# A change to a kernel

A Trainium2 kernel in Tile. Each change is traced through the code before it is run; then its result is given, and at the end why.

## The inputs

The reference program's inputs, by name, type and shape:

~~~text
L0_attn_x: float32 [16, 512, 128]
L0_attn_Wq: float32 [128, 128]
L0_attn_bq: float32 [128]
L0_attn_Wk: float32 [128, 128]
L0_attn_bk: float32 [128]
L0_attn_Wv: float32 [128, 128]
L0_attn_bv: float32 [128]
L0_attn_Wo: float32 [128, 128]
L0_attn_bo: float32 [128]
L0_ffn_gate_w: float32 [8, 128]
L0_ffn_w1: float32 [8, 512, 128]
L0_ffn_w2: float32 [8, 128, 512]
L0_ffn_w3: float32 [8, 512, 128]
~~~

## The kernel

This version passes the check below.

~~~python
import math
from contextlib import ExitStack
import concourse.bass as bass
import concourse.tile as tile
from concourse import mybir
from concourse._compat import with_exitstack
from concourse.masks import make_identity
F32 = mybir.dt.float32
F32R = mybir.dt.float32r
BF16 = mybir.dt.bfloat16
AF = mybir.ActivationFunctionType
ALU = mybir.AluOpType
AX = mybir.AxisListType
P = 128
NHEADS = 16
DK = 8
NG = 4
HR = 32
NPC = 3
HV = 32
GROUPS = (3, 4, 4, 3, 2)
SPG = max(GROUPS)
BIG = 3.0e38
LEAD = 20
LN_EPS = 1e-5
DEN_MIN = 1e-9
JITTER2 = 0.02
@with_exitstack
def post_ln_layer(
    ctx: ExitStack,
    tc: tile.TileContext,
    x: bass.AP,
    wqT: bass.AP,
    bq: bass.AP,
    wkT: bass.AP,
    bk: bass.AP,
    wvT: bass.AP,
    bv: bass.AP,
    woT: bass.AP,
    bo: bass.AP,
    gateT: bass.AP,
    w1T: bass.AP,
    w2T: bass.AP,
    w3T: bass.AP,
    out: bass.AP,
):
    nc = tc.nc
    B, L, D = x.shape
    E, F = w1T.shape[1], w1T.shape[2]
    NT = L // P
    NFC = F // P
    SCALE = 1.0 / math.sqrt(DK)
    assert D == P and L == 512 and NT == 4
    const = ctx.enter_context(tc.tile_pool(name="const", bufs=1))
    work = ctx.enter_context(tc.tile_pool(name="work", bufs=2))
    small = ctx.enter_context(tc.tile_pool(name="small", bufs=2))
    ps = ctx.enter_context(tc.tile_pool(name="ps", bufs=1, space=bass.MemoryType.PSUM))
    group = ctx.enter_context(tc.tile_pool(name="group", bufs=3))
    dram = ctx.enter_context(tc.tile_pool(name="dram", bufs=2, space=bass.MemoryType.DRAM))
    banks = ps.tile([P, 8, 512], F32, name="banks")
    SCORES, MAXIMA, HIDDEN, ELSE, AV = 0, 2, 4, 6, 7
    freed = {k: 0 for k in range(AV)}
    held = []
    shared = [True]
    dealt = [0]
    def age(*ks):
        return min(dealt[0] - freed[k] if k in freed else -1 for k in ks)
    def take(k):
        del freed[k]
        return k
    def release(*ks):
        for k in ks:
            assert k not in freed
            freed[k] = dealt[0]
    def take_pair(home):
        if shared[0] and (home != HIDDEN or AV in freed):
            home = max((SCORES, MAXIMA, HIDDEN), key=lambda k: age(k, k + 1))
        k = home
        return take(k), take(k + 1)
    def pair(ks):
        return banks[:, ks[0] : ks[1] + 1, :]
    def one(dtype=F32):
        def worth(k):
            return age(k, k ^ 1) - 800 if k < ELSE else min(age(k), 800)
        k = max((k for k in sorted(freed) if shared[0] or k >= ELSE), key=worth)
        held.append(take(k))
        bank = banks[:, k, :]
        return bank if dtype == F32 else bank.bitcast(dtype)
    def mm(out, lhsT, rhs, start=True, stop=True):
        nc.tensor.matmul(out, lhsT, rhs, start=start, stop=stop)
        dealt[0] += 2 * rhs.shape[-1]
    class Counted:
        ISSUE = 150
        walked = 0
        def __getattr__(self, name):
            op = getattr(nc.vector, name)
            def counted(*args, **kwargs):
                wide = max(a[:].free_size() for a in args if hasattr(a, "shape"))
                self.walked += wide + self.ISSUE
                return op(*args, **kwargs)
            return counted
    dve = Counted()
    def turned(out, src, identity):
        nc.tensor.transpose(out, src, identity)
        dealt[0] += P
    ident = const.tile([P, P], F32, name="ident")
    make_identity(nc, ident)
    xts = {}
    def load_x(b):
        xt = work.tile([P, NT, D], F32, tag="xt", name=f"xt{b}", bufs=3)
        nc.sync.dma_start(xt, x[b].rearrange("(p t) d -> p t d", t=NT))
        xts[b] = xt
    load_x(0)
    dense = const.tile([P, 4, D], F32, name="dense")
    for i, w in enumerate((wqT, wkT, wvT, woT)):
        nc.sync.dma_start(dense[:, i, :], w)
    gate = const.tile([P, E], F32, name="gate")
    nc.sync.dma_start(gate, gateT)
    bvb = const.tile([P, D], F32, name="bvb")
    nc.sync.dma_start(bvb, bv.partition_broadcast(P))
    bob = const.tile([P, D], F32, name="bob")
    nc.sync.dma_start(bob, bo.partition_broadcast(P))
    bqk = const.tile([P, 2], F32, name="bqk")
    for i, bias in enumerate((bq, bk)):
        nc.sync.dma_start(bqk[:, i : i + 1], bias.rearrange("(d o) -> d o", o=1))
    NOPS = 3
    qts, kts, mts = [], [], []
    for i in range(NOPS):
        qts.append(const.tile([P, 2, L], F32R, name=f"qt{i}"))
        kts.append(const.tile([P, 2, L], F32R, name=f"kt{i}"))
        mts.append(const.tile([P, 2, L], BF16, name=f"mt{i}"))
    ones_b = const.tile([P, P], BF16, name="ones_b")
    nc.gpsimd.memset(ones_b, 1.0)
    ident_b = const.tile([P, P], BF16, name="ident_b")
    dve.tensor_copy(ident_b, ident)
    keymask = const.tile([P, 1], F32, name="keymask")
    dve.memset(keymask, 1.0)
    dve.memset(keymask[0:1, :], 0.0)
    vaugs = []
    for i in range(2):
        va = const.tile([P, NT, NHEADS, HV], F32, name=f"vaug{i}")
        nc.gpsimd.memset(va, 0.0)
        nc.gpsimd.memset(va[:, :, :, 16:18], 2.0)
        dve.tensor_scalar(
            va[:, 0, :, 17:18], va[:, 0, :, 17:18], keymask, None, ALU.mult
        )
        vaugs.append(va)
    revidx = const.tile([P, E], F32, name="revidx")
    for e in range(E):
        dve.memset(revidx[:, e : e + 1], float(E - e))
    mhalf = const.tile([P, NT], F32, name="mhalf")
    dve.memset(mhalf, -0.5)
    WROW = 2 * F + NFC * D
    wcat = dram.tile([E * P, WROW], F32, name="wcat")
    def concat_weights():
        rows = wcat.rearrange("(e p) c -> p e c", p=P)
        nc.sync.dma_start(rows[:, :, 0:F], w1T)
        nc.sync.dma_start(rows[:, :, F : 2 * F], w3T)
        nc.sync.dma_start(rows[:, :, 2 * F : WROW], w2T.rearrange("p e c d -> p e (c d)"))
    def tiles_of(cap):
        return 2 * cap // P + E - 1
    CAP = SPG * L
    JT = CAP // P
    KT = tiles_of(CAP)
    before = const.tile([P, P], F32, name="before")
    nc.gpsimd.memset(before, 1.0)
    nc.gpsimd.affine_select(
        before, before, pattern=[[1, P]], compare_op=ALU.is_gt, fill=0.0, base=0,
        channel_multiplier=-1,
    )
    zeros = const.tile([P, 512], F32, name="zeros")
    nc.gpsimd.memset(zeros, 0.0)
    ones = const.tile([P, P], F32, name="ones")
    nc.gpsimd.memset(ones, 1.0)
    ones8 = const.tile([P, E], F32, name="ones8")
    dve.memset(ones8, 1.0)
    zero8 = const.tile([P, E], F32, name="zero8")
    dve.memset(zero8, 0.0)
    edge = const.tile([P, JT], F32, name="edge")
    for j in range(JT):
        dve.memset(edge[:, j : j + 1], float(j * P))
    kidx = const.tile([P, KT], F32, name="kidx")
    for k in range(KT):
        dve.memset(kidx[:, k : k + 1], float(k))
    pidx_i = const.tile([P, 1], mybir.dt.int32, name="pidx_i")
    nc.gpsimd.iota(pidx_i, pattern=[[0, 1]], base=0, channel_multiplier=1)
    pidx = const.tile([P, 1], F32, name="pidx")
    dve.tensor_copy(pidx, pidx_i)
    def transposed(dst, src_tiles):
        for t, s in enumerate(src_tiles):
            turned(dst[:, t * P : (t + 1) * P], s, ident)
    def layernorm(dst, z, tag):
        st = small.tile([P, NT, 6], F32, tag="lnst", name=f"lnst{tag}")
        mv = small.tile([P, NT, 2], F32, tag="lnmv", name=f"lnmv{tag}")
        for t in range(NT):
            dve.bn_stats(st[:, t, :], z[:, t, :])
            if t % 2 == 1:
                yield None
        for t in range(NT):
            dve.bn_aggr(mv[:, t, :], st[:, t, :])
        rs = small.tile([P, NT], F32, tag="lnrs", name=f"lnrs{tag}")
        dve.tensor_scalar_add(rs, mv[:, :, 1], LN_EPS)
        nc.gpsimd.tensor_tensor(rs, rs, mhalf, ALU.pow)
        yield None
        yield None
        off = small.tile([P, NT], F32, tag="lnoff", name=f"lnoff{tag}")
        dve.scalar_tensor_tensor(off, mv[:, :, 0], -1.0, rs, ALU.mult, ALU.mult)
        for t in range(NT):
            nc.scalar.activation(
                dst[:, t, :], z[:, t, :], AF.Identity, bias=off[:, t : t + 1],
                scale=rs[:, t : t + 1],
            )
    ONE = "one"
    PAIR = "pair"
    TURN = "turn"
    NOW = "now"
    SCORE = 680
    qkrows, xTs, vas, xbs, nms, oTs = {}, {}, {}, {}, {}, {}
    def project(b):
        xt = xts[b]
        yield ONE
        pt = one()
        transposed(pt, [xt[:, t, :] for t in range(NT)])
        xT = work.tile([P, L], F32, tag="xT", name=f"xT{b}", bufs=3)
        nc.scalar.copy(xT, pt)
        xTs[b] = xT
        qkrows[b] = [
            dram.tile([NHEADS, HR, L], F32, tag=f"{n}row", name=f"{n}row{b}") for n in "qk"
        ]
        for i, rows in enumerate(qkrows[b]):
            yield ONE
            qk = one()
            mm(qk, dense[:, i, :], xT)
            hi = work.tile([P, L], F32R, tag=f"hi{i}", name=f"hi{i}_{b}", bufs=1)
            nc.scalar.activation(hi, qk, AF.Identity, bias=bqk[:, i : i + 1])
            lo = work.tile([P, L], F32R, tag=f"lo{i}", name=f"lo{i}_{b}", bufs=1)
            dve.scalar_tensor_tensor(
                lo, qk, bqk[:, i : i + 1], hi.bitcast(F32), ALU.add, ALU.subtract
            )
            for r, src in enumerate(((hi, lo, lo, hi), (hi, lo, hi, lo))[i]):
                nc.sync.dma_start(rows[:, DK * r : DK * r + DK, :], src.bitcast(F32))
    def values(b):
        yield ONE
        xt, xT = xts.pop(b), xTs.pop(b)
        xb = work.tile([P, NT, D], F32, tag="xb", name=f"xb{b}", bufs=3)
        nc.gpsimd.tensor_tensor(
            xb, xt, bob.unsqueeze(1).to_broadcast([P, NT, D]), ALU.add
        )
        va = vaugs[b % 2]
        pv = one()
        for t in range(NT):
            mm(pv[:, t * D : (t + 1) * D], xT[:, t * P : (t + 1) * P], dense[:, 2, :])
        dve.tensor_tensor(
            va[:, :, :, 0:DK],
            pv.rearrange("p (t h d) -> p t h d", t=NT, d=DK),
            bvb.rearrange("p (h d) -> p h d", d=DK).unsqueeze(1).to_broadcast([P, NT, NHEADS, DK]),
            ALU.add,
        )
        nc.gpsimd.tensor_copy(va[:, 1:NT, :, DK : 2 * DK], va[:, 1:NT, :, 0:DK])
        dve.tensor_scalar(
            va[:, 0, :, DK : 2 * DK], va[:, 0, :, 0:DK], keymask, None, ALU.mult
        )
        xbs[b], vas[b] = xb, va
    def operands(b, half):
        return tuple(o[(2 * b + half) % NOPS] for o in (qts, kts, mts))
    def load_operands(b, half):
        for o, rows in zip(operands(b, half), qkrows[b]):
            nc.sync.dma_start(
                o.bitcast(F32),
                rows[8 * half : 8 * half + 8, :, :].rearrange("(s j) r l -> (j r) s l", j=4),
            )
    def maxima(b, n):
        half, s, t, m = n // 16, n // 8 % 2, n // 2 % 4, 1 - n % 2
        qt, kt, _ = operands(b, half)
        if n % 16 == 0:
            nms[b, half] = small.tile([P, NT, 2, 4], F32, tag="nm", name=f"nm{b}_{half}")
        ks = take_pair(MAXIMA)
        pm = pair(ks)
        for u in range(2):
            at = slice(HR * (2 * m + u), HR * (2 * m + u + 1))
            nc.tensor.matmul(
                pm[:, u, :], qt[at, s, t * P : (t + 1) * P], kt[at, s, :], start=True, stop=True
            )
        dealt[0] += SCORE // 2
        return ks, nms[b, half][:, t, s, 2 * m : 2 * m + 2]
    def reduce_maxima(ks, nm):
        dve.tensor_reduce(nm, pair(ks), AX.X, ALU.max, negate=True)
        release(*ks)
    def put_maxima(b, half):
        yield NOW
        nm = nms.pop((b, half)).rearrange("p t s j -> p t j s")
        pc = small.tile([P, NT, 4, NPC, 2], BF16, tag="pc", name=f"pc{b}_{half}")
        for r in range(NPC):
            dve.tensor_copy(pc[:, :, :, r, :], nm)
            if r < NPC - 1:
                rest = small.tile([P, NT, 4, 2], F32, tag="rest", name=f"rest{b}_{half}_{r}")
                dve.tensor_tensor(rest, nm, pc[:, :, :, r, :], ALU.subtract)
                nm = rest
        yield ONE
        n = 8 * NPC
        pm = one(BF16)
        for t in range(NT):
            turned(
                pm[0:n, t * P : (t + 1) * P],
                pc[:, t, :, :, :].rearrange("p j r s -> p (j r s)"), ident_b,
            )
        mT = work.tile([n, L], BF16, tag="mT", name=f"mT{b}_{half}", bufs=1)
        nc.scalar.copy(mT, pm[0:n, 0:L])
        mt = operands(b, half)[2]
        for j in range(4):
            nc.sync.dma_start(
                mt[HR * j : HR * j + NPC, :, :], mT[2 * NPC * j : 2 * NPC * (j + 1), :]
            )
    exs = {}
    def scores(b, n):
        g, c, m = n // 8, n // 2 % 4, n % 2
        qt, kt, mt = operands(b, g // 2)
        ks = take_pair(SCORES)
        pc = pair(ks)
        for first in (True, False):
            for u in range(2):
                at = HR * (2 * m + u)
                if first:
                    nc.tensor.matmul(
                        pc[:, u, :], ones_b[at : at + NPC, :], mt[at : at + NPC, g % 2, :],
                        start=True, stop=False,
                    )
                else:
                    nc.tensor.matmul(
                        pc[:, u, :], kt[at : at + HR, g % 2, c * P : (c + 1) * P],
                        qt[at : at + HR, g % 2, :], start=False, stop=True,
                    )
            if first:
                yield
        dealt[0] += SCORE // 2
        yield ks
    def exponentials(b, n, ks):
        ex = work.tile([P, 2, L], F32, tag="ex", name=f"ex{b}_{n}", bufs=4)
        nc.scalar.activation(ex, pair(ks), AF.Exp, scale=SCALE)
        release(*ks)
        exs[b, n] = ex
    def weighted(b, n):
        g, c = n // 8, n // 2 % 4
        av, ex = banks[:, AV, :], (exs.pop((b, n)), exs.pop((b, n + 1)))
        for j in range(4):
            nc.tensor.matmul(
                av[32 * j : 32 * j + 32, :], vas[b][:, c, 4 * g + j, :], ex[j // 2][:, j % 2, :],
                start=(c == 0), stop=(c == NT - 1),
            )
        dealt[0] += 2 * L
        if c == NT - 1:
            oT = work.tile([P, L], F32, tag="oT", name=f"oT{b}_{g}", bufs=5)
            nc.scalar.copy(oT, av)
            oTs[b, g] = oT
    def after_attention(b, grp):
        at = work.tile([P, NT, D], F32, tag="at", name=f"at{b}", bufs=1)
        aw = work.tile([P, NT, NHEADS, 18], F32, tag="aw", name=f"aw{b}", bufs=1)
        for t in range(NT):
            yield ONE
            po = one()
            transposed(po, [oTs[b, g][:, t * P : (t + 1) * P] for g in range(NG)])
            nc.scalar.copy(aw[:, t, :, :], po.rearrange("p (h r) -> p h r", r=HV)[:, :, 0:18])
        yield None
        n = NT * NHEADS
        heads = aw.rearrange("p t h r -> p (t h) r")
        dve.scalar_tensor_tensor(
            heads[:, :, 17], heads[:, :, 16], DEN_MIN, heads[:, :, 17], ALU.mult, ALU.max
        )
        den = small.tile([P, n, 2], F32, tag="den", name=f"den{b}")
        dve.reciprocal(den, heads[:, :, 16:18])
        yield None
        both = work.tile([P, n, 2, DK], F32, tag="both", name=f"both{b}", bufs=1)
        dve.tensor_tensor(
            both,
            heads[:, :, 0:16].rearrange("p h (s d) -> p h s d", d=DK),
            den.unsqueeze(3).to_broadcast([P, n, 2, DK]),
            ALU.mult,
        )
        nc.gpsimd.tensor_tensor(
            at.rearrange("p t (h d) -> p (t h) d", d=DK), both[:, :, 0, :], both[:, :, 1, :], ALU.add
        )
        yield None
        yield ONE
        pa = one()
        transposed(pa, [at[:, t, :] for t in range(NT)])
        aT = work.tile([P, L], F32, tag="aT", name=f"aT{b}", bufs=1)
        nc.scalar.copy(aT, pa)
        yield ONE
        pa = one()
        for t in range(NT):
            mm(pa[:, t * D : (t + 1) * D], aT[:, t * P : (t + 1) * P], dense[:, 3, :])
        z = work.tile([P, NT, D], F32, tag="z", name=f"z{b}")
        dve.tensor_tensor(
            z, pa.rearrange("p (t d) -> p t d", d=D), xbs.pop(b), ALU.add
        )
        yield None
        x1 = work.tile([P, NT, D], F32, tag="x1", name=f"x1_{b}")
        yield from layernorm(x1, z, f"a{b}")
        nc.sync.dma_start(grp.x1[b - grp.first], x1.rearrange("p t d -> p (t d)"))
        yield ONE
        px = one()
        transposed(px, [x1[:, t, :] for t in range(NT)])
        x1T = work.tile([P, L], F32, tag="x1T", name=f"x1T{b}", bufs=1)
        nc.scalar.copy(x1T, px)
        yield from route(b, x1, x1T, grp)
        if b == grp.first + grp.size - 1:
            yield None
            yield from plan(grp)
            ready.append(grp)
    class Group:
        def __init__(self, g):
            self.g, self.size, self.first = g, GROUPS[g], sum(GROUPS[:g])
            self.cap = self.size * L
            self.tiles = tiles_of(self.cap)
            self.puts = f"puts{g}"
            self.xg = xgs[g % 2][0 : E * self.cap, :]
            self.yg = dram.tile([KT * P, D], F32, tag="yg", name=f"yg{g}")[0 : self.tiles * P, :]
            self.x1 = dram.tile([SPG, P, NT * D], F32, tag="x1d", name=f"x1d{g}", bufs=3)
            self.wts = group.tile([P, SPG, 2, NT], F32, tag="wts", name=f"wts{g}")
            self.rank = group.tile([P, SPG, 2, NT], F32, tag="rk", name=f"rk{g}")
            self.oh = group.tile([P, SPG, 2 * NT, E], F32, tag="oh", name=f"oh{g}")
            self.count = zero8
            self.last = False
    xgs = []
    for i in range(2):
        xgs.append(dram.tile([E * CAP, D], F32, name=f"xg{i}", bufs=1))
    CLEARS = 8
    def clear(i, part):
        rows = E * CAP // CLEARS
        wide = rows * D // P
        nc.sync.dma_start(
            xgs[i][part * rows : (part + 1) * rows, :]
            .rearrange("(p r) d -> p (r d)", p=P).rearrange("p (n c) -> p n c", c=512),
            zeros.unsqueeze(1).to_broadcast([P, wide // 512, 512]),
        )
    def route(b, x1, x1T, grp):
        i = b - grp.first
        yield ONE
        pg = one()
        for t in range(NT):
            mm(pg[:, t * E : (t + 1) * E], x1T[:, t * P : (t + 1) * P], gate)
        lg = small.tile([P, 2, NT, E], F32, tag="lg", name=f"lg{b}")
        nc.scalar.copy(lg[:, 0, :, :], pg[:, 0 : NT * E].rearrange("p (t e) -> p t e", e=E))
        mx = small.tile([P, 2, NT], F32, tag="mx", name=f"mx{b}")
        oh = grp.oh[:, i, :, :].rearrange("p (s t) e -> p s t e", s=2)
        ix = small.tile([P, 2, NT], F32, tag="ix", name=f"ix{b}")
        wide = [P, NT, E]
        for s in range(2):
            yield None
            if s == 1:
                dve.scalar_tensor_tensor(
                    lg[:, 1, :, :], oh[:, 0, :, :], -BIG, lg[:, 0, :, :], ALU.mult, ALU.add
                )
            dve.tensor_reduce(mx[:, s, :], lg[:, s, :, :], AX.X, ALU.max)
            eq = small.tile(wide, F32, tag="eq", name=f"eq{b}_{s}")
            dve.tensor_tensor(
                eq, lg[:, s, :, :], mx[:, s, :].unsqueeze(2).to_broadcast(wide), ALU.is_equal
            )
            dve.tensor_tensor(eq, eq, revidx.unsqueeze(1).to_broadcast(wide), ALU.mult)
            dve.tensor_reduce(ix[:, s, :], eq, AX.X, ALU.max)
            dve.tensor_tensor(
                oh[:, s, :, :], eq, ix[:, s, :].unsqueeze(2).to_broadcast(wide), ALU.is_equal
            )
        yield None
        ab = small.tile(wide, F32, tag="ab", name=f"ab{b}")
        dve.scalar_tensor_tensor(
            ab, lg[:, 0, :, :], -1.0, lg[:, 0, :, :], ALU.mult, ALU.max
        )
        fac = small.tile([P, 2, NT, E], F32, tag="fac", name=f"fac{b}")
        for s in range(2):
            dve.tensor_tensor(
                fac[:, s, :, :], ab, mx[:, s, :].unsqueeze(2).to_broadcast(wide), ALU.max
            )
        yield None
        dif = small.tile([P, 2 * NT, E], F32, tag="dif", name=f"dif{b}")
        dve.tensor_tensor(
            dif,
            mx.rearrange("p s t -> p (s t)").unsqueeze(2).to_broadcast([P, 2 * NT, E]),
            lg.rearrange("p s t e -> p (s t) e"),
            ALU.subtract,
        )
        keep = small.tile([P, 2 * NT, E], F32, tag="keep", name=f"keep{b}")
        dve.scalar_tensor_tensor(
            keep, fac.rearrange("p s t e -> p (s t) e"), JITTER2, dif, ALU.mult, ALU.is_ge
        )
        ez = small.tile([P, 2 * NT, E], F32, tag="ez", name=f"ez{b}")
        nc.scalar.activation(ez, dif, AF.Exp, scale=-1.0)
        yield None
        dve.tensor_tensor(ez, ez, keep, ALU.mult)
        sm = small.tile([P, 2 * NT], F32, tag="sm", name=f"sm{b}")
        dve.tensor_reduce(sm, ez, AX.X, ALU.add)
        dve.reciprocal(sm, sm)
        dve.scalar_tensor_tensor(
            ez, oh.rearrange("p s t e -> p (s t) e"), 0.5,
            sm.unsqueeze(2).to_broadcast([P, 2 * NT, E]), ALU.mult, ALU.mult,
        )
        dve.tensor_reduce(
            grp.wts[:, i, :, :], ez.rearrange("p (s t) e -> p s t e", s=2), AX.X, ALU.add
        )
        sel = small.tile(wide, F32, tag="sel", name=f"sel{b}")
        dve.tensor_tensor(sel, oh[:, 0, :, :], oh[:, 1, :, :], ALU.add)
        yield ONE
        flat = sel.rearrange("p t e -> p (t e)")
        n = NT * E
        pk = one()
        mm(pk[:, 0:n], before, flat)
        mm(pk[:, n : 2 * n], ones, flat)
        pre = small.tile([P, 2, NT, E], F32, tag="pre", name=f"pre{b}")
        nc.scalar.copy(pre, pk[:, 0 : 2 * n].rearrange("p (s t e) -> p s t e", s=2, e=E))
        yield None
        rank = small.tile([P, NT + 1, E], F32, tag="rank", name=f"rank{b}")
        dve.tensor_copy(rank[:, 0, :], grp.count)
        for t in range(NT):
            dve.tensor_tensor(
                rank[:, t + 1, :], rank[:, t, :], pre[:, 1, t, :], ALU.add
            )
        grp.count = rank[:, NT, :]
        full = small.tile(wide, F32, tag="full", name=f"full{b}")
        dve.tensor_tensor(
            full, rank[:, 0:NT, :], pre[:, 0, :, :], ALU.add
        )
        yield None
        own = small.tile([P, 2, NT, E], F32, tag="own", name=f"own{b}")
        for s in range(2):
            dve.tensor_tensor(own[:, s, :, :], oh[:, s, :, :], full, ALU.mult)
        dve.tensor_reduce(grp.rank[:, i, :, :], own, AX.X, ALU.add)
        slot = small.tile([P, 2, NT], F32, tag="slot", name=f"slot{b}")
        dve.tensor_scalar(
            slot, ix, -float(grp.cap), float(E * grp.cap), ALU.mult, ALU.add
        )
        sloti = small.tile([P, 2, NT], mybir.dt.int32, tag="sloti", name=f"sloti{b}")
        dve.tensor_tensor(sloti, slot, grp.rank[:, i, :, :], ALU.add)
        for t in range(NT):
            yield None
            for s in range(2):
                put = nc.gpsimd.indirect_dma_start(
                    out=grp.xg, out_offset=bass.IndirectOffsetOnAxis(ap=sloti[:, s, t : t + 1], axis=0),
                    in_=x1[:, t, :], in_offset=None,
                    bounds_check=E * grp.cap - 1, oob_is_err=True,
                )
                tc.declare_no_dep(put.ins, group=grp.puts, reason="rows of different tokens")
                tc.add_to_no_dep_group(grp.puts, put.ins)
    def plan(grp):
        g, I32 = grp.g, mybir.dt.int32
        JT, KT = grp.cap // P, grp.tiles
        full = small.tile([P, E, JT], F32, tag="pl_full", name=f"pl_full{g}")
        dve.tensor_tensor(
            full, grp.count.unsqueeze(2).to_broadcast([P, E, JT]),
            edge[:, 0:JT].unsqueeze(1).to_broadcast([P, E, JT]), ALU.is_gt,
        )
        num = small.tile([P, E], F32, tag="pl_num", name=f"pl_num{g}")
        dve.tensor_reduce(num, full, AX.X, ALU.add)
        end = small.tile([P, E], F32, tag="pl_end", name=f"pl_end{g}")
        dve.tensor_tensor_scan(end, ones8, num, 0.0, ALU.mult, ALU.add)
        yield None
        past = small.tile([P, KT, E], F32, tag="pl_past", name=f"pl_past{g}")
        wide = [P, KT, E]
        dve.tensor_tensor(
            past, kidx[:, 0:KT].unsqueeze(2).to_broadcast(wide), end.unsqueeze(1).to_broadcast(wide), ALU.is_ge
        )
        ek = small.tile([P, KT], F32, tag="pl_ek", name=f"pl_ek{g}")
        dve.tensor_reduce(ek, past, AX.X, ALU.add)
        dve.tensor_tensor(past, past, num.unsqueeze(1).to_broadcast(wide), ALU.mult)
        jk = small.tile([P, KT], F32, tag="pl_jk", name=f"pl_jk{g}")
        dve.tensor_reduce(jk, past, AX.X, ALU.add)
        dve.tensor_tensor(jk, kidx[:, 0:KT], jk, ALU.subtract)
        yield None
        dve.tensor_scalar_min(ek, ek, float(E - 1))
        dve.tensor_scalar_min(jk, jk, float(JT - 1))
        grp.wrow = group.tile([P, KT], I32, tag="wrow", name=f"wrow{g}")
        dve.tensor_scalar(grp.wrow, ek, float(P), pidx, ALU.mult, ALU.add)
        dve.tensor_scalar(jk, jk, float(P), pidx, ALU.mult, ALU.add)
        grp.xrow = group.tile([P, KT], I32, tag="xrow", name=f"xrow{g}")
        dve.scalar_tensor_tensor(grp.xrow, ek, float(grp.cap), jk, ALU.mult, ALU.add)
        first = small.tile([P, E], F32, tag="pl_first", name=f"pl_first{g}")
        dve.tensor_tensor(first, end, num, ALU.subtract)
        dve.tensor_scalar_mul(first, first, float(P))
        n = grp.size * 2 * NT
        yield None
        base = small.tile([P, n, E], F32, tag="pl_base", name=f"pl_base{g}")
        dve.tensor_tensor(
            base, grp.oh[:, 0 : grp.size, :, :].rearrange("p i q e -> p (i q) e"),
            first.unsqueeze(1).to_broadcast([P, n, E]), ALU.mult,
        )
        back = small.tile([P, n], F32, tag="pl_back", name=f"pl_back{g}")
        dve.tensor_reduce(back, base, AX.X, ALU.add)
        grp.yrow = group.tile([P, SPG, 2, NT], I32, tag="yrow", name=f"yrow{g}")
        dve.tensor_tensor(
            grp.yrow[:, 0 : grp.size, :, :].rearrange("p i s t -> p (i s t)"), back,
            grp.rank[:, 0 : grp.size, :, :].rearrange("p i s t -> p (i s t)"), ALU.add,
        )
    def fetch(grp, k):
        g = grp.g
        ws = work.tile([P, WROW], F32, tag="ws", name=f"ws{g}_{k}", bufs=6)
        nc.gpsimd.indirect_dma_start(
            out=ws, out_offset=None, in_=wcat,
            in_offset=bass.IndirectOffsetOnAxis(ap=grp.wrow[:, k : k + 1], axis=0),
            bounds_check=E * P - 1, oob_is_err=True,
        )
        xs = work.tile([P, D], F32, tag="xs", name=f"xs{g}_{k}", bufs=3)
        nc.gpsimd.indirect_dma_start(
            out=xs, out_offset=None, in_=grp.xg,
            in_offset=bass.IndirectOffsetOnAxis(ap=grp.xrow[:, k : k + 1], axis=0),
            bounds_check=E * grp.cap - 1, oob_is_err=True,
        )
        return ws, xs
    def experts(grp):
        g, KT = grp.g, grp.tiles
        got, xsTs, hTs = {}, {}, {}
        def up(k, s, ks):
            for c in range(NFC):
                if c == NFC // 2:
                    yield None
                f = s * F + c * P
                mm(banks[:, ks[s], c * P : (c + 1) * P], got[k][0][:, f : f + P], xsTs[k])
        def activate(k, ks):
            th = work.tile([P, 512], F32, tag="th", name=f"th{g}_{k}", bufs=2)
            nc.scalar.activation(th, banks[:, ks[0], :], AF.Tanh, scale=0.5)
            hT = work.tile([P, 512], F32, tag="hT", name=f"hT{g}_{k}", bufs=3)
            def before():
                dve.scalar_tensor_tensor(th, th, 1.0, banks[:, ks[0], :], ALU.add, ALU.mult)
                release(ks[0])
            def beside():
                dve.tensor_tensor(hT, th, banks[:, ks[1], :], ALU.mult)
                release(ks[1])
                hTs[k] = hT
            late.append(before)
            return beside
        def down_and_turn(j, k):
            pt = one()
            yx = work.tile([P, 2, D], F32, tag="yx", name=f"yx{g}_{k}", bufs=4)
            lo, hi = 0 if j >= 0 else 1, 2 if k < KT else 1
            if k < KT:
                turned(pt[:, D : 2 * D], got[k][1], ident)
                xsTs[k] = yx[:, 1, :]
            if j >= 0:
                while j not in hTs:
                    late.pop(0)()
                ws, hT = got.pop(j)[0], hTs.pop(j)
                for c in range(NFC):
                    mm(
                        pt[:, 0:D], hT[:, c * P : (c + 1) * P],
                        ws[:, 2 * F + c * D : 2 * F + (c + 1) * D],
                        start=(c == 0), stop=(c == NFC - 1),
                    )
            nc.scalar.copy(
                yx[:, lo:hi, :], pt[:, lo * D : hi * D].rearrange("p (s d) -> p s d", d=D)
            )
            if j >= 0:
                nc.sync.dma_start(grp.yg[j * P : (j + 1) * P, :], yx[:, 0, :])
        for k in range(AHEAD):
            got[k] = fetch(grp, k)
        for _ in range(WAIT):
            yield TURN
        yield ONE
        down_and_turn(-1, 0)
        for k in range(KT + 2):
            grp.last = k >= KT - 1
            if k < KT:
                yield PAIR
                ks = take_pair(HIDDEN)
                yield from up(k, 0, ks)
                beside = activate(k, ks)
            if k > 1 or k + 1 < KT:
                yield ONE
                down_and_turn(k - 2, k + 1)
            if k < KT:
                yield None
                yield from up(k, 1, ks)
                late.append(beside)
                if k + AHEAD < KT:
                    got[k + AHEAD] = fetch(grp, k + AHEAD)
    def finish(grp, i):
        b = grp.first + i
        yield None
        yt = work.tile([P, 2, NT, D], F32, tag="yt", name=f"yt{b}", bufs=1)
        for t in range(NT):
            yield None
            for s in range(2):
                nc.gpsimd.indirect_dma_start(
                    out=yt[:, s, t, :], out_offset=None, in_=grp.yg,
                    in_offset=bass.IndirectOffsetOnAxis(ap=grp.yrow[:, i, s, t : t + 1], axis=0),
                    bounds_check=grp.tiles * P - 1, oob_is_err=True,
                )
        for _ in range(spare[0]):
            yield None
        xr = work.tile([P, NT, D], F32, tag="xr", name=f"xr{b}", bufs=1)
        nc.sync.dma_start(xr.rearrange("p t d -> p (t d)"), grp.x1[i])
        z = work.tile([P, NT, D], F32, tag="z", name=f"z2_{b}")
        for t in range(NT):
            w = grp.wts[:, i, :, t : t + 1]
            dve.scalar_tensor_tensor(
                z[:, t, :], yt[:, 0, t, :], w[:, 0, :], xr[:, t, :], ALU.mult, ALU.add
            )
            dve.scalar_tensor_tensor(
                z[:, t, :], yt[:, 1, t, :], w[:, 1, :], z[:, t, :], ALU.mult, ALU.add
            )
            if t % 2 == 1:
                yield None
        y = work.tile([P, NT, D], F32, tag="y", name=f"y{b}", bufs=1)
        yield from layernorm(y, z, f"f{b}")
        nc.sync.dma_start(out[b].rearrange("(p t) d -> p t d", t=NT), y)
    ready, finishing, late = [], [], []
    spare = [3]
    UNITS = 32
    FULL = 2400
    EASE = 2300
    PATIENCE = 3
    WAIT = 8
    AHEAD = 3
    CHAIN = 32
    BASE = 1450
    TILE = 12 * 2 * P + P
    grps, active, begun, finals, running = {}, [], {}, [], []
    class Steps:
        def __init__(self, gen):
            self.gen, self.last = gen, None
            self.more()
        def of(self, grp):
            self.grp, self.left = grp, grp.tiles * TILE
            after = grp.first + grp.size + (GROUPS[grp.g + 1] if grp.g + 1 < len(GROUPS) else 0)
            self.until = UNITS * after + CHAIN + WAIT - 2
            return self
        def more(self):
            self.need = next(self.gen, "end")
            while held:
                release(held.pop())
            return self.need != "end"
    def start(turn, gen):
        begun.setdefault(turn, []).append(gen)
    def call(f, *args):
        yield None
        f(*args)
    for b in range(B):
        at = UNITS * b
        if b > 0:
            start(at - UNITS + 5, call(load_operands, b, 0))
            start(at - UNITS + 20, call(load_operands, b, 1))
            start(at - UNITS + 3, values(b))
        if b > 1:
            start(at - 2 * UNITS + 8, call(load_x, b))
            start(at - 2 * UNITS + 22, project(b))
    start(-LEAD + 1, call(load_x, 1))
    start(-LEAD + 4, project(1))
    start(-LEAD + 8, values(0))
    for part in range(CLEARS):
        start(-8 + 5 * part, call(clear, 0, part))
        start(2 * UNITS + 8 * part, call(clear, 1, part))
    start(UNITS + 16, call(concat_weights))
    def everything():
        for gen in (project(0),):
            gen = Steps(gen)
            while gen.more():
                pass
        for half in range(2):
            load_operands(0, half)
        turn, last_final, carry, served = -LEAD, -UNITS, 0, dve.walked
        end = UNITS * B
        while turn < end + 2 or active or running or finishing or ready or late:
            b, n = divmod(turn, UNITS)
            now, ahead = 0 <= turn < end, turn + LEAD < end
            if turn == end + 2:
                release(AV)
            before_turn = dealt[0]
            served = min(served + EASE, dve.walked)
            shared[0] = turn >= end + 2 or all(gen.need == TURN for gen in running)
            if now:
                unit = scores(b, n)
                next(unit)
            if ahead:
                pm = maxima(*divmod(turn + LEAD, UNITS))
            if now:
                exponentials(b, n, next(unit))
            if ahead:
                reduce_maxima(*pm)
                if (turn + LEAD) % 16 == 15:
                    gen = put_maxima((turn + LEAD) // UNITS, (turn + LEAD) % UNITS // 16)
                    active.insert(0, Steps(gen))
            while late:
                late.pop(0)()
            active.extend(Steps(gen) for gen in begun.pop(turn, []))
            if n == 2 and 0 < b <= B:
                g = next(g for g in range(len(GROUPS)) if b <= sum(GROUPS[: g + 1]))
                if g not in grps:
                    grps[g] = Group(g)
                active.append(Steps(after_attention(b - 1, grps[g])))
            if finishing and (turn - last_final >= UNITS - 10 or turn >= end):
                if not any(gen in active for gen in finals):
                    finals.append(Steps(finishing.pop(0)))
                    active.append(finals[-1])
                    last_final = turn
            if ready and all(gen.grp.last for gen in running) and len(running) < 2:
                grp = ready.pop(0)
                running.append(Steps(experts(grp)).of(grp))
            gen = next((gen for gen in active if gen.need == ONE), None)
            order = [gen] if gen else []
            order += [gen for gen in active if gen.need != ONE]
            for gen in order:
                if gen.last is None:
                    gen.last = turn
                if gen.need in (ONE, NOW) or dve.walked - served < FULL or turn - gen.last > PATIENCE:
                    gen.last = turn
                    if not gen.more():
                        active.remove(gen)
            if n % 2 == 1 and 1 < turn <= end + 1:
                weighted(*divmod(turn - 3, UNITS))
            for gen in running:
                if gen.need == TURN:
                    gen.more()
            if running:
                gen = running[0]
                goal = gen.left / max(gen.until - turn, 1)
                if turn >= end and gen.grp.g == len(GROUPS) - 1:
                    goal = TILE // 2
                    spare[0] = 6 if finishing else 0
                elif turn < end:
                    goal += BASE
                carry += goal
            else:
                carry = 0
            while running and dealt[0] - before_turn < carry:
                gen, at = running[0], dealt[0]
                if gen.need == TURN:
                    break
                if gen.need == PAIR and (not shared[0] or len(freed) < 6):
                    while late:
                        late.pop(0)()
                if not gen.more():
                    running.pop(0)
                    finishing.extend(finish(gen.grp, i) for i in range(gen.grp.size))
                gen.left -= dealt[0] - at
            carry = max(-600, min(600, carry - dealt[0] + before_turn))
            turn += 1
    with tc.manual_schedule(
        engines={mybir.EngineType.PE, mybir.EngineType.DVE, mybir.EngineType.Activation}
    ):
        everything()
def kernel(**inputs):
    import numpy as np
    import concourse.bacc as bacc
    from concourse.bass_utils import run_bass_kernel_spmd
    def lay(a, *perm):
        a = np.asarray(a)
        return np.ascontiguousarray(a.transpose(perm) if perm else a)
    g = {k: np.asarray(v) for k, v in inputs.items()}
    E, F, D = g["L0_ffn_w1"].shape
    laid = {
        "x": lay(g["L0_attn_x"]),
        "wqT": lay(g["L0_attn_Wq"], 1, 0), "bq": lay(g["L0_attn_bq"]),
        "wkT": lay(g["L0_attn_Wk"], 1, 0), "bk": lay(g["L0_attn_bk"]),
        "wvT": lay(g["L0_attn_Wv"], 1, 0), "bv": lay(g["L0_attn_bv"]),
        "woT": lay(g["L0_attn_Wo"], 1, 0), "bo": lay(g["L0_attn_bo"]),
        "gateT": lay(g["L0_ffn_gate_w"], 1, 0),
        "w1T": lay(g["L0_ffn_w1"], 2, 0, 1),
        "w2T": lay(g["L0_ffn_w2"].reshape(E, D, F // P, P), 3, 0, 2, 1),
        "w3T": lay(g["L0_ffn_w3"], 2, 0, 1),
    }
    nc = bacc.Bacc("TRN2", target_bir_lowering=False, num_devices=1)
    arrays, args = {}, []
    for name, a in laid.items():
        arrays[f"in_{name}"] = a
        args.append(
            nc.dram_tensor(f"in_{name}", a.shape, mybir.dt.from_np(a.dtype), kind="ExternalInput").ap()
        )
    args.append(nc.dram_tensor("out_0", laid["x"].shape, F32, kind="ExternalOutput").ap())
    with tile.TileContext(nc) as tc:
        post_ln_layer(tc, *args)
    r = run_bass_kernel_spmd(nc, [arrays], core_ids=[0])
    return r.results[0]["out_0"]
~~~

## The check

Each version is built for the chip and then run in the instruction-level simulator with its race detector on. The run must end, and the outputs must be finite and agree with the reference within bounds. A version can fail by a data race, a semaphore race, a deadlock, NaN or inf, wrong values, a read of memory that it has not written, or a refusal by the build. The simulator fills memory that was never written with NaN and refuses most reads of bytes that still belong to an earlier tile. Tile gives a tile its slot at its first write; tiles of one tag take their slots in the order in which the code first writes them, while other ready work may be reordered; a deadlock over slots is found when the kernel is built.

## Change 1, to the kernel above

~~~diff
--- before.py
+++ after.py
@@ -214,6 +214,7 @@
     PAIR = "pair"
     TURN = "turn"
     NOW = "now"
+    POOL = "pool"
     SCORE = 680
     qkrows, xTs, vas, xbs, nms, oTs = {}, {}, {}, {}, {}, {}
     def project(b):
@@ -531,8 +532,8 @@
         sloti = small.tile([P, 2, NT], mybir.dt.int32, tag="sloti", name=f"sloti{b}")
         dve.tensor_tensor(sloti, slot, grp.rank[:, i, :, :], ALU.add)
         for t in range(NT):
-            yield None
             for s in range(2):
+                yield POOL
                 put = nc.gpsimd.indirect_dma_start(
                     out=grp.xg, out_offset=bass.IndirectOffsetOnAxis(ap=sloti[:, s, t : t + 1], axis=0),
                     in_=x1[:, t, :], in_offset=None,
@@ -567,11 +568,11 @@
         yield None
         dve.tensor_scalar_min(ek, ek, float(E - 1))
         dve.tensor_scalar_min(jk, jk, float(JT - 1))
-        grp.wrow = group.tile([P, KT], I32, tag="wrow", name=f"wrow{g}")
-        dve.tensor_scalar(grp.wrow, ek, float(P), pidx, ALU.mult, ALU.add)
-        dve.tensor_scalar(jk, jk, float(P), pidx, ALU.mult, ALU.add)
-        grp.xrow = group.tile([P, KT], I32, tag="xrow", name=f"xrow{g}")
-        dve.scalar_tensor_tensor(grp.xrow, ek, float(grp.cap), jk, ALU.mult, ALU.add)
+        grp.rows = group.tile([P, 2 * KT], I32, tag="rows", name=f"rows{g}")
+        rows = grp.rows.rearrange("p (k s) -> p k s", s=2)
+        dve.tensor_scalar_mul(rows[:, :, 0], ek, float(P))
+        dve.tensor_scalar_mul(jk, jk, float(P))
+        dve.scalar_tensor_tensor(rows[:, :, 1], ek, float(grp.cap), jk, ALU.mult, ALU.add)
         first = small.tile([P, E], F32, tag="pl_first", name=f"pl_first{g}")
         dve.tensor_tensor(first, end, num, ALU.subtract)
         dve.tensor_scalar_mul(first, first, float(P))
@@ -589,20 +590,28 @@
             grp.yrow[:, 0 : grp.size, :, :].rearrange("p i s t -> p (i s t)"), back,
             grp.rank[:, 0 : grp.size, :, :].rearrange("p i s t -> p (i s t)"), ALU.add,
         )
+    FETCHES = 4
     def fetch(grp, k):
         g = grp.g
         ws = work.tile([P, WROW], F32, tag="ws", name=f"ws{g}_{k}", bufs=6)
-        nc.gpsimd.indirect_dma_start(
-            out=ws, out_offset=None, in_=wcat,
-            in_offset=bass.IndirectOffsetOnAxis(ap=grp.wrow[:, k : k + 1], axis=0),
-            bounds_check=E * P - 1, oob_is_err=True,
-        )
+        if k % FETCHES == 0:
+            why = "plan() clamps both"
+            n = min(2 * FETCHES, 2 * (grp.tiles - k))
+            _, at = nc.values_load_multi_w_load_instructions(
+                grp.rows[0:1, 2 * k : 2 * k + n], engines=[mybir.EngineType.SP], min_val=0,
+                max_val=E * CAP, skip_runtime_bounds_check_because=why,
+            )
+            grp.at = [
+                nc.s_assert_within(
+                    r, 0, (E * grp.cap - P) if i % 2 else (E - 1) * P,
+                    skip_runtime_bounds_check_because=why,
+                )
+                for i, r in enumerate(at)
+            ]
+        wat, xat = grp.at[k % FETCHES * 2 : k % FETCHES * 2 + 2]
+        nc.sync.dma_start(ws, wcat[bass.ds(wat, P), :])
         xs = work.tile([P, D], F32, tag="xs", name=f"xs{g}_{k}", bufs=3)
-        nc.gpsimd.indirect_dma_start(
-            out=xs, out_offset=None, in_=grp.xg,
-            in_offset=bass.IndirectOffsetOnAxis(ap=grp.xrow[:, k : k + 1], axis=0),
-            bounds_check=E * grp.cap - 1, oob_is_err=True,
-        )
+        nc.sync.dma_start(xs, grp.xg[bass.ds(xat, P), :])
         return ws, xs
     def experts(grp):
         g, KT = grp.g, grp.tiles
@@ -675,8 +684,8 @@
         yield None
         yt = work.tile([P, 2, NT, D], F32, tag="yt", name=f"yt{b}", bufs=1)
         for t in range(NT):
-            yield None
             for s in range(2):
+                yield POOL
                 nc.gpsimd.indirect_dma_start(
                     out=yt[:, s, t, :], out_offset=None, in_=grp.yg,
                     in_offset=bass.IndirectOffsetOnAxis(ap=grp.yrow[:, i, s, t : t + 1], axis=0),
@@ -795,11 +804,14 @@
             gen = next((gen for gen in active if gen.need == ONE), None)
             order = [gen] if gen else []
             order += [gen for gen in active if gen.need != ONE]
+            put = None
             for gen in order:
+                if gen.need == POOL and put:
+                    continue
                 if gen.last is None:
                     gen.last = turn
-                if gen.need in (ONE, NOW) or dve.walked - served < FULL or turn - gen.last > PATIENCE:
-                    gen.last = turn
+                if gen.need in (ONE, NOW, POOL) or dve.walked - served < FULL or turn >= end or turn - gen.last > PATIENCE:
+                    gen.last, put = turn, put or gen.need == POOL
                     if not gen.more():
                         active.remove(gen)
             if n % 2 == 1 and 1 < turn <= end + 1:
~~~

### Trace

1. The diff in order.
 - `POOL = "pool"`: a new step label.
 - `route`: `yield None` per `t` becomes `yield POOL` per `(t, s)`, before each put into `grp.xg`.
 - `plan`: tags `wrow` and `xrow` give way to one tag `rows`, `[P, 2*KT]` int32, even columns weights and odd columns tokens, without `pidx`.
 - `fetch`: two Pool gathers become register loads plus two SP DMAs, with dynamic slices of `wcat` and `grp.xg`.
 - `finish`: `yield POOL` before each gather into `yt`.
 - Main loop: at most one POOL step a turn, POOL steps exempt from the DVE gate, and the gate off when `turn >= end`.

2. Names. `POOL` is set beside `NOW`, before any generator runs. `FETCHES` is set in the outer body before `everything()`. `grp.wrow` and `grp.xrow` had readers only in the two removed gathers. `grp.at` is set at `k % 4 == 0`, and k=0 is the first fetch of each group. No name is read unset.

3. Are the row numbers right without `pidx`? The old gather took row `ek*128 + p` on partition p. The new copy takes rows `wat..wat+127` with `wat = ek*128`, which gives the same rows. For tokens the old row was `ek*cap + jk*128 + p`; the new base is `ek*cap + jk*128`. Equal. `tensor_scalar_mul(jk, jk, float(P))` precedes the fused operation that reads `jk`.

4. Only partition 0 is loaded: does it stand for all? `num` comes from `grp.count`, which sums `pre[:, 1, t, :]`, the product with `ones`, so every partition holds the same total. `edge` and `kidx` are equal on all partitions. `before` enters route's `full` and `grp.rank`, which stay out of `rows`. Partition 0 is representative.

5. Bounds. For size 4, cap=2048 and tiles=2*2048/128+E-1, which with E=8 is 39. `ek <= E-1` gives `wat <= (E-1)*128`, as asserted. `jk <= JT-1` gives at most `(E-1)*cap + cap - 128 = E*cap - P`, the asserted limit; the slice then ends exactly at `E*cap`. For a padding k past the last used tile, `ek` is clamped. `jk` is k minus a sum of `num` that does not exceed k, so it is not negative. The load limit `E*CAP` covers both kinds.

6. Register indices. k=0 loads columns 0..7; k=1 uses `at[2:4]`; k=3 uses `at[6:8]`. k=4 reloads columns 8..15. k=36 with 39 tiles loads `min(8, 6)=6`, and k=38 uses `at[4:6]`. With 31 or 23 tiles, k=28 or k=20 loads 6 and the last fetch uses `at[4:6]` again. Even index gets the weight limit and odd the token limit, matching the layout.

7. Can one group's values be overwritten by another's while needed? `grp.at` belongs to the group. The next `experts` starts when `grp.last`, that is k >= KT-1, while the final fetch is issued at k=KT-4. Thus at most a few batches of eight are live. The size of the register file is not printed, so it decides nothing here.

8. Is the register load ordered after DVE's writes of `rows`? `ready.append(grp)` follows `plan`, and the Steps constructor issues the first three fetches after that. The load reads tile `grp.rows`, so the DVE-to-SP dependency is tracked. The tag has three slots, one per group, and three groups are never between `plan` and their last fetch together.

9. Ordering of the DRAM reads. The puts are exempt only among `grp.puts`; the fetch is outside that group, so it waits for the puts and for `clear`. `wcat` was written by `concat_weights` around turn 48, before the first group's plan at turn 3*32+2 plus about 38. How finely a dynamic slice is tracked is not printed; its asserted range spans the region. The reverse hazard, group g+2 putting into the same `xgs`: group 0's `until` is 32*7+38=262, while group 2's first put comes near 32*8+2+25=283. Its fetches are issued earlier, so the write-after-read is seen.

10. The skill's DMA page says two DMAs through one engine are not ordered and that completion is signalled by the semaphore. Here `ws` and `xs` are consumed by PE only, each through tile dependencies, so queue order is not relied on. Rows of 6 KiB and 512 B over 128 partitions stay far below the 65,535 descriptor limit. A plain DRAM-to-SBUF copy of one dtype suits SP.

11. Can SP block itself? `ws` has 6 slots and `xs` 3. At most AHEAD=3 fetched tiles precede the current one, and `down_and_turn(k-2, ...)` retires `ws` two later: live k-2..k+3 is six. The fetch of k+3 comes after `down_and_turn(k-2)`, so its slot's predecessor, k-3, has finished in program order. `xs` k+3 replaces k, turned earlier. No cycle appears.

12. POOL scheduling. With `put` true, a second POOL generator is skipped but remains in `active`, and next turn the oldest goes first. `after_attention` has 8 POOL steps and `finish` 8, so 16 per 32 turns: no starvation. The chain grows to about 33 steps plus `plan`, overlapping its successor by some turns. By then the earlier one, apart from `plan`, only reads `x1` and `sloti`, each with two slots, replaced two sequences later.

13. Does slower `finish` hold `yg`? Group 1 ends near 32*11+38=390 and its four finals at 22 to 30 turns gather by about 490. Group 3 is ready near 488, waits 8 TURN steps and stores first around k=2, near 500. For group 4 and group 2, the gate is off after `end`=512, which speeds the finals. No inversion is shown.

14. Space: `rows` takes 39*2*4=312 bytes per slot against two tags of 156; no growth of note.

15. Weighing. No step gives a certain fault. The riskiest new access is the dynamic read of `grp.xg` on SP, closed by the asserted range and by the fetch lying outside `grp.puts`. The remaining doubts are the slower `finish` of step 13 and the register supply. The forecast is that the check is met.

Verdict before the run: it passes the check (chance of passing: 72 in 100).

### Result

The version deadlocked.

~~~text
DeadlockException: Deadlock detected!
Tile xr7_14360 (needed by I-14361, InstDMACopy from kernel.py::697) is waiting for a slot of tag 'xr' of pool 'work' (bufs=1); all of that tag's slots are held by xr6_13525.
Tile yt7_13782 (needed by I-13815, InstDMACopy from kernel.py::689) is waiting for a slot of tag 'yt' of pool 'work' (bufs=1); all of that tag's slots are held by yt6_13072.
Tile wts4_12542 (needed by I-13140, InstTensorReduce from kernel.py::100) is waiting for a slot of tag 'wts' of pool 'group' (bufs=3); all of that tag's slots are held by wts1_2615, wts2_5902, wts3_9606.
Tile xs3_3_13254 (needed by I-13255, InstDMACopy from kernel.py::614) is waiting for a slot of tag 'xs' of pool 'work' (bufs=3); all of that tag's slots are held by xs3_0_13125, xs3_1_13129, xs3_2_13133.
If the tiles on a line above must be live at the same time, raise bufs= for their tag or give some of them another tag.
  line 878, in kernel: with tile.TileContext(nc) as tc:
~~~

## Trying a fix

The root is the `wts` line. I-13140 is a DVE reduction in `route` writing `wts4`; all three slots are held by `wts1`, `wts2`, `wts3`. `wts1` is last read in `finish` for sequence 6, whose combine follows `xr6_13525`. DVE keeps code order, so the write waits for a later read. The `xs3_3`, `yt7` and `xr7` lines follow from stalled engines. The change's `yield POOL` per gather gives `finish` eight such steps instead of four, shared with `route`, and pushed that combine back. This repair lets group 1's weights outlive group 4's first route: four slots put `wts4` over `wts0`. That keeps one gather per turn, where a shorter `finish` would undo it. `yg` gets three.

~~~diff
--- before.py
+++ after.py
@@ -416,7 +416,7 @@
             self.puts = f"puts{g}"
             self.xg = xgs[g % 2][0 : E * self.cap, :]
-            self.yg = dram.tile([KT * P, D], F32, tag="yg", name=f"yg{g}")[0 : self.tiles * P, :]
+            self.yg = dram.tile([KT * P, D], F32, tag="yg", name=f"yg{g}", bufs=3)[0 : self.tiles * P, :]
             self.x1 = dram.tile([SPG, P, NT * D], F32, tag="x1d", name=f"x1d{g}", bufs=3)
-            self.wts = group.tile([P, SPG, 2, NT], F32, tag="wts", name=f"wts{g}")
+            self.wts = group.tile([P, SPG, 2, NT], F32, tag="wts", name=f"wts{g}", bufs=4)
             self.rank = group.tile([P, SPG, 2, NT], F32, tag="rk", name=f"rk{g}")
             self.oh = group.tile([P, SPG, 2 * NT, E], F32, tag="oh", name=f"oh{g}")
~~~

With four slots `wts4` follows `wts0`, whose finals ended long before. The other group tags are released by `plan`, the fetches or the gathers, not by the late combine. The cost is 128 bytes a partition against an estimated 207 of 208 KiB. What remains is a fault hidden behind this one, in the register loads or dynamic slices; it weighs less than the closed cycle. Chance of passing: 77 in 100.

The patched version passed the check.

The run confirms that the slot cycle is gone and the build completes; the patched version was not run on a chip. The patch cures the fault and gives up no overlap, only 128 bytes a partition. No run tested the `yg` hunk alone, so it is not proven. "where a shorter `finish` would undo it" is false: fewer steps at `for _ in range(spare[0])` would leave one gather per turn.

## Why change 1 failed

DVE is listed in `tc.manual_schedule`, so it keeps the order in which the code issues its instructions. Where the last use of the tile whose slot it takes is on DVE too, a tile's first write there must come after that use. Before the change nothing enforced that for `wts`: the same three slots served, and finals of fewer steps evidently kept the last read ahead of group 4's first write. The fourth slot no longer relies on that timing.

On a chip. The build stops while the instructions are being ordered, so no program exists and nothing reaches a chip.

The trace in hindsight. Step 13 came closest and went wrong. It put group 1's finals at "gather by about 490" and tested only `yg`. The same lateness was never set against `wts`, whose life runs from `route` to the last combine in `finish`; step 8 counted the three slots for `rows` only, whose life ends at the last fetch.

The printed code gives the count: `after_attention` for batch 14 starts at turn 482 and passes 21 yields before writing `grp.wts`, so about turn 502 if ungated, since the first two pieces run in turn 482. The reads in `finish` come after the gathers and three `spare` steps, so 490 would put the last read near 494 if ungated, about eight turns ahead, and the gate may hold each `yield None` up to four turns. The 490 was itself too early: the name `yt6_13072`, made just before batch 6's eight gathers, is only 68 ids ahead of `I-13140`, fewer than ten turns of attention work issue. The relief at `turn >= end`, 512, did not restore the order: the name `xr6_13525`, which batch 6's combine reads, still comes after `I-13140`.

Step 12's "no starvation" counted POOL steps and left out the gated ones. Step 11 found no cycle for `xs`, which holds locally; its line in the message is likely a consequence. The patched version passed with `xs` left at three slots.

To carry over. When a change delays the reads that free a tile, or brings forward the write that takes its slot, on an engine kept in program order, compare, for every tag concerned, the turn of the last read with the turn at which the code first writes the tile `bufs` generations later.
